# Transformer block: cross-attention, self-attention and a top-two mixture of experts

A Trainium2 kernel in raw Bass, and a series of changes to it. Each change is traced through the code, then its result is given.

The kernel runs one loop of `NSLOT` slots on `pe`, `act` and `vector`, while `sync` and `pool` loop over the `NCH` = 104 chunks of context. Each of the first `NCH` slots handles one chunk of cross-attention, and the function `tile` places step d of token tile t in slot 29 + 26t + d, so the self-attention of the first three tiles is threaded between the chunks and that of the fourth follows them. Projections rotate through two PSUM banks `pj`: `projections` lists their uses in order, `take` waits until the use two before has been read, and `vector` counts the reads in `proj_read`. One SBUF buffer, `wqt` (also called `wot`), holds `wq` first and then in turn the weights `wo`, `aq` and `ap_`, which `sync` reloads behind counts that `pe` raises. All order between engines comes from explicit semaphores, and the expert layers follow after the slots.

## The inputs

The reference program's inputs, by name, type and shape:

~~~text
x: float32 [8, 64, 512]
ctx_1024: float32 [8, 1601, 512]
L0_xattn_Wq: float32 [512, 512]
L0_xattn_bq: float32 [512]
L0_xattn_Wk: float32 [512, 512]
L0_xattn_bk: float32 [512]
L0_xattn_Wv: float32 [512, 512]
L0_xattn_bv: float32 [512]
L0_xattn_Wo: float32 [512, 512]
L0_xattn_bo: float32 [512]
L0_attn_Wk: float32 [512, 64]
L0_attn_Wv: float32 [512, 64]
L0_attn_Wq: float32 [8, 512, 64]
L0_attn_Wp: float32 [512, 512]
L0_attn_bp: float32 [512]
L0_ffn_rW: float32 [512, 8]
L0_ffn_rb: float32 [8]
L0_ffn_W1: float32 [8, 512, 2048]
L0_ffn_b1: float32 [8, 2048]
L0_ffn_W2: float32 [8, 2048, 512]
L0_ffn_b2: float32 [8, 512]
L0_ffn_sW1: float32 [2, 512, 2048]
L0_ffn_sb1: float32 [2, 2048]
L0_ffn_sW2: float32 [2, 2048, 512]
L0_ffn_sb2: float32 [2, 512]
~~~

## The kernel

This version passes the check below. Parts that the changes do not touch are left out, as marked.

~~~python
from contextlib import ExitStack
import concourse.bass as bass
from concourse import mybir
F32 = mybir.dt.float32
F32R = mybir.dt.float32r
BF16 = mybir.dt.bfloat16
U32 = mybir.dt.uint32
I32 = mybir.dt.int32
ALU = mybir.AluOpType
ACT = mybir.ActivationFunctionType
AX = mybir.AxisListType
P = 128
D = 512
NB = 8
NQ = 64
SKV = 1601
PARTS = [(0, 256), (256, 256), (512, 256), (768, 256), (1024, 256), (1280, 321)]
NPT = len(PARTS)
WID = 322
EPS = 1e-5
XSCALE = float(32) ** -0.5
ASCALE = float(512) ** -0.5
NE = 8
HID = 2048
NPART = NPT * NB
PER = 13
NCH = PER * NB
VR = 4
NR = 9
NBLK = 15
STEPS = ((0, (("w",),)), (2, (("turn",),)), (3, (("q",),)), (4, (("kv",),)), (5, (("sc",),)), (8, (("pt",),)),
         (9, (("o", 0), ("o", 1))), (10, (("pr",),)))
NSLOT = NCH + 14
def first(i):
    return PER * (i // NPT) + 2 * (i % NPT)
def chunks_of(i):
    return 3 if i % NPT == NPT - 1 else 2
def width(i):
    return PARTS[i % NPT][1]
def chunk(n):
    b, r = divmod(n, PER)
    q = min(r // 2, NPT - 1)
    k = r - 2 * q
    return b * NPT + q, k, min(P, PARTS[q][1] - k * P)
def key_groups(slot):
    early, late = [], []
    for i in range(1, NPART):
        f = first(i - 1)
        if chunks_of(i - 1) == 2:
            early += [(i, 0)] * (slot == f) + [(i, 2)] * (slot == f + 1)
            late += [(i, 1)] * (slot == f) + [(i, 3)] * (slot == f + 1)
        else:
            early += [(i, 0)] * (slot == f) + [(i, 2)] * (slot == f + 1) + [(i, 3)] * (slot == f + 2)
            late += [(i, 1)] * (slot == f)
    return early, late
def ending(slot, lag):
    b, r = divmod(slot - (PER - 1) - lag, PER)
    return b if r == 0 and 0 <= b < NB else None
def tile(slot, d):
    t, r = divmod(slot - (2 * PER + 3) - d, 2 * PER)
    return t if r == 0 and 0 <= t < 4 else None
def norm(l, t):
    return t if l == 0 else 4 + 2 * t + l - 1
def projections():
    uses = [("k", 0, g) for g in range(4)] + [("v", 0), ("v", 1)]
    for n in range(NSLOT):
        early, late = key_groups(n)
        for d, what in STEPS:
            if tile(n, d) is not None:
                uses += [w[:1] + (tile(n, d),) + w[1:] for w in what]
# ... lines 71 to 74 left out
        uses += [("k", i, g) for i, g in late]
        if n + 2 < NCH:
            uses.append(("v", n + 2))
    return uses
def build(nc, x, ctx0, ctx1, ctx2, ctx3, ctx4, ctx5, wq, bq, wk, bk, wv, bv, wo, bo, ak, av, aq, ap_, abp, rw, rb,
# ... lines 80 to 82 left out
    with st:
        def sb(name, shape, dt=F32):
            return st.enter_context(nc.sbuf_tensor(name, shape, dt))
        bank = [st.enter_context(nc.psum_tensor(f"bank{i}", [P, 512], F32)) for i in range(4)]
        po = st.enter_context(nc.psum_tensor("po", [P, 2048], F32))
# ... lines 88 to 121 left out
        V2 = sb("V2", [P, P])
        mx = sb("mx", [P, 8])
        rs = sb("rs", [P, 8])
        Q2 = oT = xa
        pT = xaT[:, :, :].rearrange("p c k -> p (c k)")
        smv = sm[:].rearrange("p (a s) -> p a s", s=64)
        hr = (sm, xa)
        wT = pT[0:10, :]
        b1r = K2[:, :, :].rearrange("p a k -> p (a k)")[:, 0:16 * NBLK].rearrange("p (k j) -> p k j", j=16)
        part1 = ExitStack()
        def sb1(name, shape, dt=F32):
            return part1.enter_context(nc.sbuf_tensor(name, shape, dt))
# ... lines 134 to 142 left out
        va = sb1("va", [P, VR, 2 * D], F32R)
        wqt = sb1("wqt", [P, 4, D])
        wot = wqt
        qc = sb1("qc", [P, 4, D])
        qbh = sb1("qbh", [P, 2, 4, 256], F32R)
# ... lines 148 to 163 left out
        G = sb("G", [P, 2, 4, P], BF16)
# ... lines 165 to 167 left out
        GT = sb("GT", [P, 2, 4, P], F32R)
# ... lines 169 to 171 left out
        tif = sb("tif", [P, 4, 8])
        pr = sb("pr", [P, 4, 4])
        wts = sb("wts", [P, 4, 10])
        oh = sb("oh", [P, 2, 4, 8])
# ... lines 176 to 189 left out
        def sb3(name, shape, dt=F32):
            return part3.enter_context(nc.sbuf_tensor(name, shape, dt))
# ... lines 192 to 201 left out
        GA = xT[:, 0, :].rearrange("p (t k) -> p t k", t=4)
        GB = xT[:, 1, :].rearrange("p (t k) -> p t k", t=4)
# ... lines 204 to 209 left out
        names = (
            "wk_in wv_in wq_in wo_in aq_in ap_in x_in bk_in small_in ctx0_in ctx1_in out_in "
            "k_pe v_pe s_pe p_pe d_pe wo_pe xt_pe q_pe xa_pe q2_pe kv_pe s2_pe pt_pe o_pe pr_pe gate_pe pos_pe wt_pe ga_pe gt_pe gc_pe "
            "hu_pe dn_pe y_pe ru_pe rd_pe sc_pe end_pe "
            "wkh_act wvh_act ch_act kh_act t_act vh_act ln_act ex_act qh_act out_act rstd_act xt_act q_act "
            "exp_act xh_act gap_act wT_act ge_act wh_act gw_act rg_act yh_act "
            "pad_dve eps_dve iota_dve idb_dve wkl_dve wvl_dve cl_dve bqs_dve xr_dve proj_read f_dve sh_dve sl_dve "
            "ql_dve out_dve cr_dve bn_dve xn_dve xa_dve xt_dve sm_dve nrm_dve xl_dve rt_dve hd_dve "
            "wl_dve xg_dve wc_dve y_dve rh_dve yl_dve sum_dve "
            "const_pool mask_pool iota_pool qz_pool sel_pool cl_pool da_pool k2_pool bp_pool wl_pool xb_pool"
        ).split()
        s = {n: st.enter_context(nc.semaphore(n)) for n in names}
        ring_in = [st.enter_context(nc.semaphore(f"ring{i}_in")) for i in range(NR)]
        b1_in = [st.enter_context(nc.semaphore(f"b1_{k}_in")) for k in range(NBLK)]
# ... lines 224 to 228 left out
        def unit_shared(e_, q, kind):
            return 8 * e_ + 2 * q + kind
        def unit_routed(k, q, kind):
            return 16 + 8 * k + 4 * kind + q
        def unit_split(m):
            return m if m < 16 else unit_routed(*divmod(m - 16, 4), 1)
        def slot(n):
            return (n + 2) % NR
        def ring_value(n):
            return 16 * ((n + 2) // NR + 1)
        RT_GATES, RT_DIFF, RT_SEL8, RT_W, RT_INT, RT_POS, RT_ALL, RT_BLOCK = 1, 10, 14, 21, 37, 39, 41, 12
        def g_value(k):
            return RT_ALL + RT_BLOCK * (k + 1)
        def v_hi(n, kn):
            return bass.AP(tensor=va, offset=2 * D * (n % VR), ap=[[2 * D * VR, kn], [544, 2], [64, 8], [1, 32]])
        def v_lo(n, kn):
            return bass.AP(tensor=va, offset=2 * D * (n % VR) + 32, ap=[[2 * D * VR, kn], [480, 2], [64, 8], [1, 32]])
        def v_read(n, kn):
            return pj[use["v", n] % 2][0:kn, :].rearrange("p (x e d) -> p e x d", x=8, e=2)
        def s_part(n, kn, l):
            return sa[0:kn, n % 2, :].rearrange("p (e x l q) -> p e x l q", e=2, x=8, l=2)[:, :, :, l, :]
        def t_read(n, kn):
            return tt[0:kn, n % 2, :].rearrange("p (x e q) -> p e x q", x=8, e=2)
        def gathered_rows(h, l, lo):
            j, e_ = divmod(h, 2)
            r0 = 64 * j + 32 * (1 - e_ if lo else e_)
            a = po[r0:r0 + 32, 1024 * e_:1024 * e_ + 1024].rearrange("p (g c) -> p g c", g=4)
            return a[:, :, 128 * j + 64 * l:128 * j + 64 * l + 64]
        def ctx_views(i):
            n, u = width(i), i % 2
            return (ctxt[:, u, 0:4 * n].rearrange("p (c k) -> p c k", c=4), cxh[:, u, :, 0:n], cxl[:, u, :, 0:n])
        def sync(e):
            def load_ctx(i):
                n = width(i)
                e.dma_start(ctxt[:, i % 2, 0:4 * n], ctxs[i % NPT][i // NPT]).then_inc(s[f"ctx{i % 2}_in"], 16)
            e.dma_start(wkt, wk).then_inc(s["wk_in"], 16)
            load_ctx(0)
            e.dma_start(bkt[:], bk).then_inc(s["bk_in"], 16)
            e.dma_start(xres[:], x).then_inc(s["x_in"], 16)
            e.dma_start(wvt[:], wv).then_inc(s["wv_in"], 16)
            e.dma_start(wqt[:], wq).then_inc(s["wq_in"], 16)
            load_ctx(1)
            for dst, src in ((bqt[:], bq), (bvt[:], bv), (bot[:], bo), (bpt[:], abp), (rbt[:], rb), (rwt[:], rw),
                             (b1s[:, 0, :], b1[8]), (b1s[:, 1, :], b1[9]), (b2t[:], b2), (akt[:], ak), (avt[:], av)):
                e.dma_start(dst, src).then_inc(s["small_in"], 16)
            e.wait_ge(s["cl_dve"], 1)
            load_ctx(2)
            e.wait_ge(s["cl_pool"], 1)
            load_ctx(3)
            e.wait_ge(s["q_pe"], 4)
            e.dma_start(wot[:], wo).then_inc(s["wo_in"], 16)
            for n in range(NCH):
                for i in range(4, NPART):
                    if first(i - 3) - 2 == n:
                        e.wait_ge(s["cl_pool"], i - 2)
                        load_ctx(i)
                t = tile(n, 0)
                if t is not None:
                    e.wait_ge(s["wo_pe"], t + 1)
                    e.dma_start(wqt[:], aq).then_inc(s["aq_in"], 16)
                t = tile(n, 3)
                if t is not None:
                    e.wait_ge(s["q2_pe"], t + 1)
                    e.dma_start(wqt[:], ap_).then_inc(s["ap_in"], 16)
                t = tile(n, 10)
                if t is not None:
                    e.wait_ge(s["pr_pe"], t + 1)
                    e.dma_start(wot[:], wo).then_inc(s["wo_in"], 16)
            def load_shared(n):
                e_, r = divmod(n, 8)
                q, kind = divmod(r, 2)
                e.dma_start(ring[:, slot(n), :], (w1, w2)[kind][8 + e_, q]).then_inc(ring_in[slot(n)], 16)
            def wait_slot(n):
                m = n - NR
                if m < 3:
                    e.wait_ge(s["wl_pool"], m + 1)
                elif m < 16:
                    e.wait_ge(s["wl_dve"], m - 2)
                else:
                    k, r = divmod(m - 16, 8)
                    kind, q = divmod(r, 4)
                    if kind == 0:
                        e.wait_ge(s["ru_pe"], 4 * k + q + 1)
                    else:
                        e.wait_ge(s["wl_dve"], 16 + 4 * k + q - 2)
            e.wait_ge(s["k_pe"], 4 * NPART)
            e.wait_ge(s["v_pe"], NCH)
            e.dma_start(aqt, aq).then_inc(ring_in[0], 16)
            e.dma_start(apt, ap_).then_inc(ring_in[1], 16)
            for n in range(5):
                load_shared(n)
            e.wait_ge(s["s_pe"], 2 * NCH)
            for n in range(5, 7):
                load_shared(n)
            e.wait_ge(s["q2_pe"], 4)
            load_shared(7)
            e.wait_ge(s["pr_pe"], 4)
            load_shared(8)
            for n in range(9, 16):
# ... lines 328 to 348 left out
        def pool(e):
# ... lines 350 to 382 left out
            def context_lo(i):
                src, hi, lo = ctx_views(i)
                e.wait_ge(s["ch_act"], i + 1)
                e.tensor_tensor(lo, src, hi.bitcast(F32), ALU.subtract).then_inc(s["cl_pool"], 1)
            def sums(n):
                kn, w, y = chunk(n)[2], n % 2, (n // PER) % 2
                e.wait_ge(s["sl_dve"], n + 1)
                if n:
                    e.wait_ge(s["da_pool"], n)
                if n % PER == 0:
                    if n >= 2 * PER:
                        e.wait_ge(s["d_pe"], n // PER - 1)
                    else:
                        e.wait_ge(s["q_pe"], 4)
# ... lines 397 to 400 left out
            def biased(t):
                e.wait_ge(s["xa_dve"], t + 1)
                e.tensor_tensor(xres[:, t, :], xres[:, t, :], bpt[:], ALU.add).then_inc(s["bp_pool"], 1)
            e.memset(K2[:], 0.0).then_inc(s["k2_pool"], 1)
            context_lo(1)
            for n in range(NCH):
                for i in range(2, NPART):
                    if first(i - 1) - 2 == n:
# ... lines 409 to 411 left out
                if t is not None and t < 3:
                    biased(t)
            e.wait_ge(s["wo_pe"], 4)
            biased(3)
            for m in range(3):
# ... lines 417 to 430 left out
        def pe(e):
            def warm(n, dst):
                for _ in range(n):
                    e.matmul(dst[:, 0:P], identb[:], identb[:], start=True, stop=True, skip_group_check=True)
            def take(*what):
                u = use[what]
                if u >= 2:
                    e.wait_ge(s["proj_read"], u - 1)
                return pj[u % 2]
# ... lines 440 to 466 left out
            def scores(n):
                i, k, kn = chunk(n)
                u, b = i % 2, i // NPT
                if n % PER == 0:
                    e.wait_ge(s["qh_act"], 4 * b + 4)
                    e.wait_ge(s["ql_dve"], 4 * b + 4)
# ... lines 473 to 485 left out
            def weighted(n):
                kn, w, b = chunk(n)[2], n % 2, n // PER
                head, tail = n % PER == 0, n % PER == PER - 1
                e.wait_ge(s["sl_dve"], n + 1)
                e.wait_ge(s["proj_read"], use["v", n] + 1)
# ... lines 491 to 497 left out
            def denominators(b):
                dst = take("d", b)
                e.wait_ge(s["da_pool"], PER * b + PER)
                if b == 0:
                    e.wait_ge(s["sel_pool"], 5)
# ... lines 503 to 506 left out
            def output(t):
                dst = take("w", t)
                e.wait_ge(s["cr_dve"], 12 * (2 * t + 1) + 12)
                e.wait_ge(s["wo_in"], 16 * (t + 1))
                for kk in range(4):
                    m = e.matmul(dst[:], cT[:, kk, :], wot[:, kk, :], start=(kk == 0), stop=(kk == 3))
                m.then_inc(s["wo_pe"], 1)
            def turn(l, t, dst):
                e.wait_ge(s["xn_dve"], 2 * l + t + 1)
                for c in range(4):
                    m = e.transpose(dst[:, c * P:(c + 1) * P], xn[:, t, c * P:(c + 1) * P], ident[:])
                m.then_inc(s["xt_pe"], 1)
            def gate(t):
                for c in range(4):
                    m = e.matmul(bank[2][:, 8 * t:8 * t + 8], xT[:, c, P * t:P * t + P], rwt[:, c, :],
                                 start=(c == 0), stop=(c == 3))
                return m
            def turn_rows(t):
                dst = take("turn", t)
                e.wait_ge(s["xa_dve"], t + 1)
                for c in range(4):
                    m = e.transpose(dst[:, c * P:(c + 1) * P], xa[:, c * P:(c + 1) * P], ident[:])
                m.then_inc(s["xa_pe"], 1)
            def self_queries(t):
                dst, w = take("q", t), wqt if t < 3 else aqt
                e.wait_ge(s["proj_read"], use["turn", t] + 1)
                if t < 3:
                    e.wait_ge(s["aq_in"], 16 * (t + 1))
                else:
                    e.wait_ge(ring_in[0], 16)
                for h in range(4):
                    for c in range(4):
                        m = e.matmul(dst[:, P * h:P * h + P], w[:, c, P * h:P * h + P], xaT[:, c, :],
                                     start=(c == 0), stop=(c == 3))
                m.then_inc(s["q2_pe"], 1)
            def self_keys(t):
                dst = take("kv", t)
                if t == 0:
                    e.wait_ge(s["small_in"], 176)
                for c in range(4):
                    e.matmul(dst[:, 0:P], akt[:, c, :], xaT[:, c, :], start=(c == 0), stop=(c == 3))
                for c in range(4):
                    m = e.matmul(dst[:, P:2 * P], xaT[:, c, :], avt[:, c, :], start=(c == 0), stop=(c == 3))
                m.then_inc(s["kv_pe"], 1)
            def self_scores(t):
                dst = take("sc", t)[:].rearrange("p (r m b s) -> p r m b s", r=2, m=2, b=2)
                e.wait_ge(s["proj_read"], use["kv", t] + 1)
                for b in range(2):
                    for mp in range(2):
                        c0 = 256 * b + 128 * mp
                        m = e.matmul(dst[:, :, mp, b, :], Q2[:, c0:c0 + 128], K2[:, :, 64 * b:64 * b + 64],
                                     start=True, stop=True)
                m.then_inc(s["s2_pe"], 1)
            def turn_attention(t):
                dst = take("pt", t)
                e.wait_ge(s["nrm_dve"], 2 * t + 2)
                for hp in range(4):
                    m = e.transpose(dst[:, P * hp:P * hp + P], sm[:, P * hp:P * hp + P], ident[:])
                m.then_inc(s["pt_pe"], 1)
            def attended(t):
                for b in range(2):
                    dst = take("o", t, b)
                    r = slice(64 * b, 64 * b + 64)
                    e.wait_ge(s["proj_read"], use["pt", t] + 1)
                    e.matmul(dst[:], V2[r, :], pT[r, :], start=True, stop=True).then_inc(s["o_pe"], 1)
            def self_output(t):
                dst, w = take("pr", t), wqt if t < 3 else apt
                e.wait_ge(s["proj_read"], use["o", t, 1] + 1)
                if t < 3:
                    e.wait_ge(s["ap_in"], 16 * (t + 1))
                else:
                    e.wait_ge(ring_in[1], 16)
                for hp in range(4):
                    m = e.matmul(dst[:], oT[:, P * hp:P * hp + P], w[:, hp, :], start=(hp == 0), stop=(hp == 3))
                m.then_inc(s["pr_pe"], 1)
            e.wait_ge(s["idb_dve"], 1)
            warm(30, bank[7])
# ... lines 584 to 587 left out
            for t in range(4):
                turn(0, t, bank[2 + t])
            e.wait_ge(s["wq_in"], 16)
            e.wait_ge(s["xt_act"], 2)
            e.wait_ge(s["xt_dve"], 2)
            for g in range(4):
                dst = bank[(6, 7, 2, 3)[g]]
                for c in range(4):
                    m = e.matmul(dst[:], wqt[:, c, g * P:(g + 1) * P], xT[:, c, :], start=(c == 0), stop=(c == 3))
                m.then_inc(s["q_pe"], 1)
            for n in range(NSLOT):
                early, late = key_groups(n)
                if n == NCH + 3:
                    e.wait_ge(s["f_dve"], 2 * NCH)
                    warm(40, bank[2])
                elif n > NCH + 4:
                    e.wait_ge(s["out_dve"], 8 * NB)
                    warm(16, bank[7])
                if tile(n, 0) is not None:
                    output(tile(n, 0))
                if tile(n, 2) is not None:
                    turn_rows(tile(n, 2))
                if tile(n, 3) is not None:
                    self_queries(tile(n, 3))
                if tile(n, 4) is not None:
                    self_keys(tile(n, 4))
                if tile(n, 5) is not None:
                    self_scores(tile(n, 5))
                if tile(n, 8) is not None:
                    turn_attention(tile(n, 8))
                if tile(n, 9) is not None:
                    attended(tile(n, 9))
                if tile(n, 10) is not None:
                    self_output(tile(n, 10))
                if n == NCH + 3:
                    e.wait_ge(s["out_dve"], 8 * NB)
                    for t in range(3):
                        turn(2, t, bank[2 + t])
                if n == NCH + 9:
                    e.wait_ge(s["xt_act"], 5)
                    for t in range(3):
                        gate(t)
                if n < NCH:
                    scores(n)
                for i, g in early:
                    keys(i, g)
                if ending(n, 2) is not None:
                    denominators(ending(n, 2))
                if 1 <= n < NCH + 1 and (n - 1) % PER:
                    weighted(n - 1)
                for i, g in late:
                    keys(i, g)
                if n + 2 < NCH:
                    values(n + 2)
                if 1 <= n < NCH + 1 and (n - 1) % PER == 0:
                    weighted(n - 1)
            turn(2, 3, bank[3])
            e.wait_ge(s["xt_act"], 6)
            gate(3).then_inc(s["gate_pe"], 1)
# ... lines 647 to 789 left out
        def act(e):
# ... lines 791 to 799 left out
            def keys_hi(i, g):
# ... lines 801 to 806 left out
                e.activation(kh[:, u, g, 0:n], pj[use["k", i, g] % 2][:, 0:n], ACT.Identity,
                             bias=bkt[:, g:g + 1]).then_inc(s["kh_act"], 1)
            def values_hi(n):
                kn = chunk(n)[2]
                e.wait_ge(s["v_pe"], n + 1)
                if n >= VR:
                    e.wait_ge(s["p_pe"], n - VR + 1)
                e.copy(v_hi(n, kn), v_read(n, kn)).then_inc(s["vh_act"], 1)
            def queries_hi(b, h):
                r = slice(32 * h, 32 * h + 32)
                if b == 0 and h == 0:
                    e.wait_ge(s["q_act"], 4)
                    e.wait_ge(s["qz_pool"], 2)
                if b >= 2 and h == 0:
                    e.wait_ge(s["s_pe"], 2 * PER * (b - 1))
                e.copy(qbh[r, b % 2, :, 64 * h:64 * h + 64], qc[r, :, 64 * b:64 * b + 64]).then_inc(s["qh_act"], 1)
            def root(l, t):
                e.wait_ge(s["bn_dve"], 2 * norm(l, t) + 2)
                e.activation(sd[:, t:t + 1], mv[:, t, 1:2], ACT.Ln, bias=epsb[:, 0:1]).then_inc(s["rstd_act"], 1)
                e.wait_ge(s["rstd_act"], 2 * norm(l, t) + 1)
                e.activation(rstd[:, t:t + 1], sd[:, t:t + 1], ACT.Exp, scale=-0.5).then_inc(s["rstd_act"], 1)
            def turned(l, t, src):
                e.wait_ge(s["xt_pe"], 2 * l + t + 1)
                e.copy(xT[:, :, t * P:(t + 1) * P],
                       src[:].rearrange("p (c k) -> p c k", c=4)).then_inc(s["xt_act"], 1)
            def split_hi(t):
                e.wait_ge(s["xt_act"], 2 + t + 1)
                e.copy(xTh[:, :, t * P:(t + 1) * P], xT[:, :, t * P:(t + 1) * P]).then_inc(s["xh_act"], 1)
            def batch_low(b):
                e.wait_ge(s["p_pe"], PER * b + PER)
                if b:
                    e.wait_ge(s["out_dve"], 8 * b)
                for h in range(4):
                    e.copy(lows[32 * h:32 * h + 32, :, :], gathered_rows(h, 0, True)).then_inc(s["out_act"], 1)
# ... lines 841 to 846 left out
            for t in range(4):
                root(0, t)
            keys_hi(0, 0)
            keys_hi(0, 1)
# ... lines 851 to 861 left out
            for g in range(4):
                e.wait_ge(s["q_pe"], g + 1)
                e.activation(qc[:, g, :], bank[(6, 7, 2, 3)[g]][:], ACT.Identity, bias=bqs[:, g:g + 1],
                             scale=XSCALE).then_inc(s["q_act"], 1)
            for h in range(4):
                queries_hi(0, h)
            for n in range(NSLOT):
                early, late = key_groups(n)
                if 1 <= n < NCH - 1:
                    values_hi(n + 1)
                if n < NCH:
                    w, kn = n % 2, chunk(n)[2]
                    if n >= 2:
# ... lines 875 to 879 left out
                    e.wait_ge(s["t_act"], 2 * n + 2)
                    e.activation(tt[0:kn, w, :], tt[0:kn, w, :], ACT.Ln, bias=1.0).then_inc(s["ln_act"], 1)
                for i, g in early:
                    keys_hi(i, g)
                if n < NCH:
                    e.wait_ge(s["ln_act"], n + 1)
                    e.activation(tt[0:kn, w, :], tt[0:kn, w, :], ACT.Exp, scale=-1.0).then_inc(s["ex_act"], 1)
                for i, g in late:
                    keys_hi(i, g)
                if ending(n, 1) is not None:
                    batch_low(ending(n, 1))
                for i in range(2, NPART):
                    if first(i - 1) - 2 == n:
                        context_hi(i)
                b, h = divmod(n + 5, PER)
                if 0 < b < NB and h < 4:
                    queries_hi(b, h)
                if tile(n, 0) is not None:
                    root(1, tile(n, 0))
                if n == NCH + 3:
                    e.wait_ge(s["wo_pe"], 4)
                    for t in range(3):
                        turned(2, t, bank[2 + t])
                        split_hi(t)
                for half in range(2):
                    t = tile(n, 5 + half)
                    if t is not None:
                        e.wait_ge(s["sm_dve"], 2 * t + 2)
                        for a in range(4 * half, 4 * half + 4):
                            m = e.activation(smv[:, a, :], smv[:, a, :], ACT.Exp, bias=mx[:, a:a + 1],
                                             accum_out=rs[:, a:a + 1])
                        m.then_inc(s["exp_act"], 1)
                if tile(n, 10) is not None:
                    root(2, tile(n, 10))
            for m in range(3):
                e.wait_ge(ring_in[slot(m)], ring_value(m))
                e.copy(wsh[:, m, :], ring[:, slot(m), :]).then_inc(s["wh_act"], 1)
            turned(2, 3, bank[3])
            split_hi(3)
            e.wait_ge(s["rt_dve"], RT_DIFF)
            e.activation(pr[:, :, 1], pr[:, :, 0], ACT.Exp).then_inc(s["gap_act"], 1)
            def weights_hi(m):
                un = unit_split(m)
                e.wait_ge(ring_in[slot(un)], ring_value(un))
                wait_weights(e, m)
                e.copy(wsh[:, m % 3, :], ring[:, slot(un), :]).then_inc(s["wh_act"], 1)
            for n in range(35):
                if n < 32:
                    e.wait_ge(s["hu_pe"], n + 1)
                    if n >= 2:
                        e.wait_ge(s["hd_dve"], 2 * (n - 2) + 2)
                    e_, j = divmod(n, 16)
                    e.activation(hr[n % 2][:], bank[n % 2][:], ACT.Gelu,
                                 bias=b1s[:, e_, j:j + 1]).then_inc(s["ge_act"], 1)
                if n == 3:
                    e.wait_ge(s["wt_pe"], 1)
# ... lines 936 to 945 left out
            def routed(k):
                y = k % 2
                for q in range(4):
# ... lines 949 to 956 left out
                    for jj in range(4):
                        j = 4 * q + jj
                        m = e.activation(hg[:, q % 2, P * jj:P * jj + P], bank[q % 2][:, P * jj:P * jj + P], ACT.Gelu,
                                         bias=b1r[:, k, j:j + 1])
                    m.then_inc(s["rg_act"], 1)
                weights_hi(16 + 4 * k + 3)
# ... lines 963 to 978 left out
        def splits_at(n):
            out_ = [m for m in range(3, 16) if (m - 3) % 2 == 0 and 4 * ((m - 3) // 2) + 3 == n]
            return out_ + [m for m in range(3, 16) if (m - 3) % 2 == 1 and 4 * ((m - 3) // 2) + 6 == n]
# ... lines 982 to 992 left out
        def vector(e):
            def keys_lo(i, g):
                u, n = i % 2, width(i)
                e.wait_ge(s["kh_act"], 4 * i + g + 1)
                e.scalar_tensor_tensor(kl[:, u, g, 0:n], pj[use["k", i, g] % 2][:, 0:n], bkt[:, g:g + 1],
                                       kh[:, u, g, 0:n].bitcast(F32), ALU.add,
                                       ALU.subtract).then_inc(s["proj_read"], 1)
            def values_lo(n):
                kn = chunk(n)[2]
                e.wait_ge(s["vh_act"], n + 1)
                e.tensor_tensor(v_lo(n, kn), v_read(n, kn), v_hi(n, kn).bitcast(F32), ALU.subtract).then_inc(s["proj_read"], 1)
            def queries_lo(b, h):
                r = slice(32 * h, 32 * h + 32)
                e.wait_ge(s["qh_act"], 4 * b + h + 1)
                e.tensor_tensor(qbl[r, b % 2, :, 64 * h:64 * h + 64], qc[r, :, 64 * b:64 * b + 64],
                                qbh[r, b % 2, :, 64 * h:64 * h + 64].bitcast(F32),
                                ALU.subtract).then_inc(s["ql_dve"], 1)
            def weights(n, hb):
                kn, w, r = chunk(n)[2], n % 2, slice(512 * hb, 512 * hb + 512)
                e.wait_ge(s["ex_act"], n + 1)
                e.scalar_tensor_tensor(tt[0:kn, w, r], scb[hb][0:kn, :], 0.0, tt[0:kn, w, r], ALU.max,
                                       ALU.add).then_inc(s["f_dve"], 1)
            def weights_hi(n):
                kn = chunk(n)[2]
                e.wait_ge(s["f_dve"], 2 * n + 2)
                if n >= 2:
                    e.wait_ge(s["p_pe"], n - 1)
                e.tensor_copy(s_part(n, kn, 0), t_read(n, kn)).then_inc(s["sh_dve"], 1)
            def weights_lo(n):
                kn = chunk(n)[2]
                e.wait_ge(s["sh_dve"], n + 1)
                e.tensor_tensor(s_part(n, kn, 1), t_read(n, kn), s_part(n, kn, 0).bitcast(F32),
                                ALU.subtract).then_inc(s["sl_dve"], 1)
            def stats_of(l, t):
                e.bn_stats(stats[:, t, :], xres[:, t, :]).then_inc(s["bn_dve"], 1)
                e.wait_ge(s["bn_dve"], 2 * norm(l, t) + 1)
                e.bn_aggr(mv[:, t, :], stats[:, t, :]).then_inc(s["bn_dve"], 1)
            def rows(l, t):
                e.wait_ge(s["rstd_act"], 2 * norm(l, t) + 2)
                e.tensor_scalar(xa[:] if l == 1 else xn[:, t, :], xres[:, t, :], mv[:, t, 0:1], rstd[:, t:t + 1],
                                ALU.subtract, ALU.mult).then_inc(s["xa_dve" if l == 1 else "xn_dve"], 1)
            def turned(l, t, src):
                e.wait_ge(s["xt_pe"], 2 * l + t + 1)
                e.tensor_copy(xT[:, :, t * P:(t + 1) * P],
                              src[:].rearrange("p (c k) -> p c k", c=4)).then_inc(s["xt_dve"], 1)
            def rows_turned(t):
                e.wait_ge(s["xa_pe"], t + 1)
                e.tensor_copy(pT, pj[use["turn", t] % 2][:]).then_inc(s["proj_read"], 1)
            def self_queries(t):
                e.wait_ge(s["q2_pe"], t + 1)
                e.tensor_copy(Q2[:].rearrange("p (b h t) -> p b h t", b=2, h=4),
                              pj[use["q", t] % 2][:].rearrange("p (h b t) -> p b h t", b=2, h=4)).then_inc(s["proj_read"], 1)
            def self_keys(t):
                src = pj[use["kv", t] % 2]
                e.wait_ge(s["kv_pe"], t + 1)
                if t == 0:
                    e.wait_ge(s["k2_pool"], 1)
                for j in range(2):
                    e.tensor_copy(K2[64 * j:64 * j + 64, j, :], src[64 * j:64 * j + 64, 0:P])
                e.tensor_copy(V2[:], src[:, P:2 * P]).then_inc(s["proj_read"], 1)
            def masked(t):
                if t == 0:
                    e.wait_ge(s["mask_pool"], 3)
                e.wait_ge(s["s2_pe"], t + 1)
                e.scalar_tensor_tensor(smv, pj[use["sc", t] % 2][:].rearrange("p (a s) -> p a s", s=64), ASCALE,
                                       mask[:].unsqueeze(1).to_broadcast([P, 8, 64]), ALU.mult,
                                       ALU.add).then_inc(s["proj_read"], 1)
                e.wait_ge(s["proj_read"], use["sc", t] + 1)
                e.tensor_reduce(mx[:], smv, AX.X, ALU.max).then_inc(s["sm_dve"], 1)
                e.wait_ge(s["sm_dve"], 2 * t + 1)
                e.tensor_scalar(mx[:], mx[:], -1.0, None, ALU.mult).then_inc(s["sm_dve"], 1)
            def softmax(t):
                e.wait_ge(s["exp_act"], 2 * t + 2)
                e.reciprocal(rs[:], rs[:]).then_inc(s["nrm_dve"], 1)
                e.wait_ge(s["nrm_dve"], 2 * t + 1)
                e.tensor_tensor(smv, smv, rs[:].unsqueeze(2).to_broadcast([P, 8, 64]), ALU.mult).then_inc(s["nrm_dve"], 1)
            def attention_turned(t):
                e.wait_ge(s["pt_pe"], t + 1)
                e.tensor_copy(pT, pj[use["pt", t] % 2][:]).then_inc(s["proj_read"], 1)
            def attended(t):
                ov = oT[:].rearrange("p (h b t) -> p h b t", h=4, b=2)
                for b in range(2):
                    e.wait_ge(s["o_pe"], 2 * t + b + 1)
                    src = pj[use["o", t, b] % 2][:].rearrange("p (h x t) -> p h x t", h=4, x=2)
                    for x_ in range(2):
                        q = slice(64 * x_, 64 * x_ + 64)
                        m = e.tensor_copy(ov[q, :, b, :], src[q, :, x_, :])
                    m.then_inc(s["proj_read"], 1)
            def self_output(t):
                e.wait_ge(s["pr_pe"], t + 1)
                e.wait_ge(s["bp_pool"], t + 1)
                e.tensor_tensor(xres[:, t, :], pj[use["pr", t] % 2][:], xres[:, t, :],
                                ALU.add).then_inc(s["proj_read"], 1)
            def split_lo(t):
                e.wait_ge(s["xh_act"], t + 1)
                c = slice(t * P, (t + 1) * P)
                e.tensor_tensor(xTl[:, :, c], xT[:, :, c], xTh[:, :, c].bitcast(F32), ALU.subtract).then_inc(s["xl_dve"], 1)
# ... lines 1090 to 1103 left out
            def denominators(b):
                e.wait_ge(s["d_pe"], b + 1)
                if b:
                    e.wait_ge(s["cr_dve"], 12 * b)
                e.tensor_copy(rden, pj[use["d", b] % 2][:, 0:256]).then_inc(s["proj_read"], 1)
            def normalised(b, g):
# ... lines 1110 to 1115 left out
                if b >= 2:
                    e.wait_ge(s["wo_pe"], b // 2)
                e.tensor_tensor(cU[:, y, g, :], cU[:, y, g, :], rd, ALU.mult).then_inc(s["cr_dve"], 1)
                e.wait_ge(s["cr_dve"], 12 * b + 3 * g + 2)
                e.tensor_tensor(cT[:, g, 64 * y:64 * y + 64], cU[:, y, g, :], bvt[:, g, :],
                                ALU.add).then_inc(s["cr_dve"], 1)
            def output(t):
                e.wait_ge(s["wo_pe"], t + 1)
                e.tensor_tensor(xres[:, t, :], pj[use["w", t] % 2][:], xres[:, t, :],
                                ALU.add).then_inc(s["proj_read"], 1)
# ... lines 1126 to 1164 left out
            for n in range(NSLOT):
                early, late = key_groups(n)
                if 1 <= n < NCH - 1:
                    values_lo(n + 1)
                t = tile(n, 0)
                if t is not None:
                    if t == 3:
                        e.wait_ge(s["d_pe"], NB)
                        for t_ in range(3):
                            rows(2, t_)
                    if t == 0:
                        e.wait_ge(s["xr_dve"], 4)
                    output(t)
                    e.wait_ge(s["proj_read"], use["w", t] + 1)
                    stats_of(1, t)
                if tile(n, 1) is not None:
                    rows(1, tile(n, 1))
                if tile(n, 2) is not None:
                    rows_turned(tile(n, 2))
                if tile(n, 3) is not None:
                    self_queries(tile(n, 3))
                if tile(n, 4) is not None:
                    self_keys(tile(n, 4))
                if tile(n, 5) is not None:
                    masked(tile(n, 5))
                if tile(n, 7) is not None:
                    softmax(tile(n, 7))
                if tile(n, 8) is not None:
                    attention_turned(tile(n, 8))
                if tile(n, 9) is not None:
                    attended(tile(n, 9))
                t = tile(n, 10)
                if t is not None:
                    self_output(t)
                    e.wait_ge(s["proj_read"], use["pr", t] + 1)
                    stats_of(2, t)
                if n in (NCH + 5, NCH + 7, NCH + 9):
                    split_lo((n - NCH - 5) // 2)
                for i, g in early:
                    keys_lo(i, g)
                if ending(n, 2) is not None:
                    denominators(ending(n, 2))
                if n < NCH:
                    weights(n, 0)
                    weights(n, 1)
                for i, g in late:
                    keys_lo(i, g)
                if ending(n, 1) is not None:
                    batch_out(ending(n, 1))
                for lag in (2, 3):
                    if ending(n, lag) is not None:
                        for g in (2 * lag - 4, 2 * lag - 3):
                            normalised(ending(n, lag), g)
                if n < NCH:
                    weights_hi(n)
                    weights_lo(n)
                b, h = divmod(n + 5, PER)
                if 0 < b < NB and h < 4:
                    queries_lo(b, h)
# ... lines 1224 to 1226 left out
            def step(instruction):
                instruction.then_inc(s["rt_dve"], 1)
                count[0] += 1
                e.wait_ge(s["rt_dve"], count[0])
# ... lines 1231 to 1235 left out
            for t in range(4):
                step(e.max_index(tidx[:, t, :], top[:, t, :], gates[:, t, :]))
            step(e.tensor_tensor(pr[:, :, 0], top[:, :, 1], top[:, :, 0], ALU.subtract))
            step(e.tensor_copy(tif[:], tidx[:]))
            for n_ in range(2):
# ... lines 1241 to 1243 left out
            e.wait_ge(s["gap_act"], 1)
            step(e.tensor_scalar(pr[:, :, 2], pr[:, :, 1], 1.0, None, ALU.add))
            step(e.reciprocal(pr[:, :, 2], pr[:, :, 2]))
            step(e.tensor_tensor(pr[:, :, 3], pr[:, :, 2], pr[:, :, 1], ALU.mult))
            for n_ in range(2):
                step(e.tensor_tensor(ohw[:, n_, :, :], oh[:, n_, :, :],
                                     pr[:, :, 2 + n_:3 + n_].to_broadcast([P, 4, 8]), ALU.mult))
            step(e.memset(wts[:], 0.5))
            step(e.tensor_tensor(wts[:, :, 0:8], ohw[:, 0, :, :], ohw[:, 1, :, :], ALU.add))
# ... lines 1253 to 1275 left out
            def build_G(k):
# ... lines 1277 to 1286 left out
                step(e.scalar_tensor_tensor(b_, gsk[:, y, :, :], 128.0, a_, ALU.is_lt, ALU.mult))
                step(e.tensor_tensor(a_, b_, pr[:, :, 2:4].rearrange("p t n -> p n t"), ALU.mult))
                step(e.tensor_tensor(c_, wk_[:, 0, 0, :], wk_[:, 0, 1, :], ALU.add))
                step(e.tensor_copy(wb[:, y, :, 0], c_))
# ... lines 1291 to 1293 left out
            def weights_split(m):
                e.wait_ge(s["wh_act"], m + 1)
                e.tensor_tensor(wsl[:, m % 3, :], ring[:, slot(unit_split(m)), :], wsh[:, m % 3, :].bitcast(F32),
                                ALU.subtract).then_inc(s["wl_dve"], 1)
            def gathered(k):
                y = k % 2
                e.wait_ge(s["ga_pe"], k + 1)
                if k >= 2:
                    e.wait_ge(s["ru_pe"], 4 * (k - 2) + 4)
                e.tensor_copy(xg[:, y, :, :], bank[3][:].rearrange("p (c k) -> p c k", c=4)).then_inc(s["xg_dve"], 1)
# ... lines 1304 to 1371 left out
def kernel(**inputs):
# ... lines 1373 to 1377 left out
    def rows(w):
        return c(w.reshape(4, P, -1).transpose(1, 0, 2))
    def spread(v):
        return c(np.broadcast_to(v.reshape(1, -1), (P, v.size)))
# ... lines 1382 to 1390 left out
    arrays["bv"] = c(np.broadcast_to(a["L0_xattn_bv"].reshape(4, P).T[:, :, None], (P, 4, 64)))
    arrays["wo"] = rows(a["L0_xattn_Wo"].T)
    arrays["bo"] = spread(a["L0_xattn_bo"])
    arrays["ak"] = rows(np.concatenate([a["L0_attn_Wk"]] * 2, axis=1))
# ... lines 1395 to 1408 left out
    args = {k: nc.dram_tensor("in_" + k, v.shape, mybir.dt.from_np(v.dtype), kind="ExternalInput").ap()
            for k, v in arrays.items()}
    o = nc.dram_tensor("out_0", (4, P, D), F32, kind="ExternalOutput").ap()
# ... lines 1412 to 1415 left out
~~~

## The check

Each version is built for the chip and then run in the instruction-level simulator with its race detector on. The run must end, and the outputs must be finite and agree with the reference within bounds. A version can fail by a data race (a PSUM bank conflict among them), a semaphore race, a deadlock, NaN or inf, wrong values, a read of memory that it has not written, or a refusal by the build. The simulator fills memory that was never written with NaN and refuses most reads of bytes that still belong to an earlier tile.

## Change 1, to the kernel above

~~~diff
--- before.py
+++ after.py
@@ -1062,7 +1062,7 @@
                 e.wait_ge(s["sm_dve"], 2 * t + 1)
                 e.tensor_scalar(mx[:], mx[:], -1.0, None, ALU.mult).then_inc(s["sm_dve"], 1)
             def softmax(t):
-                e.wait_ge(s["exp_act"], 2 * t + 2)
+                e.wait_ge(s["exp_act"], t + 1)
                 e.reciprocal(rs[:], rs[:]).then_inc(s["nrm_dve"], 1)
                 e.wait_ge(s["nrm_dve"], 2 * t + 1)
                 e.tensor_tensor(smv, smv, rs[:].unsqueeze(2).to_broadcast([P, 8, 64]), ALU.mult).then_inc(s["nrm_dve"], 1)
~~~

The change lowers the count of `exp_act` that `softmax(t)` waits for from `2 * t + 2` to `t + 1`. Two things are to be checked: whether `vh_act`, awaited in `values_lo` before `softmax`, orders tiles 0 to 2 behind both `Exp` halves, and whether for tile 3 the wait at `t + 1` still places `reciprocal` after every write of `rs` and `smv`.

In slot n `vector` opens with `values_lo(n + 1)`, which waits for `vh_act` at n + 2, and `act` raises that count with `values_hi(n + 1)` at the head of its own slot n. The `Exp` halves of tiles 0 to 2 stand in slots 34 and 35, 60 and 61, 86 and 87; `softmax` stands in 36, 62 and 88. The TensorE page of the Trainium skill states that ACT is strict FIFO, and `values_hi` of those slots is queued behind both halves. Tiles 0 to 2 stay ordered.

Tile 3 has its halves in slots 112 and 113 and `softmax` in 114. `values_lo` runs under `1 <= n < NCH - 1`, so its last slot is 102. Three tiles have left `exp_act` at 6, and the wait for 4 passes at once. Between `masked(3)` and `softmax(3)` stands `split_lo(2)`, whose `xh_act` comes from `act`'s slot 107.

Thus `reciprocal` writes all of `rs` while tile 3's activations, held only by `sm_dve` at 8, write it through `accum_out=rs[:, a:a + 1]`. Nothing orders the two writes in either direction.

Verdict: it fails with a data race.

Result: the version failed with a data race.

~~~text
RaceCondition: Single-core race (core 0)
WRITE(rs) without proper synchronization with prior op WRITE(rs) which is DVE instruction #1029, but this WRITE is only synchronized with DVE instructions through #1027.
Prior Instruction I-13339 : DVE Reciprocal wait:S[exp_act]>=4 out=[dt.float32@rs_set:[[8, 128], [1, 8]]] in=[dt.float32@rs_set:[[8, 128], [1, 8]]]  update:S[nrm_dve]++1
Current Instruction I-16644 : ACT Activation wait:S[sm_dve]>=8 out=[dt.float32@sm_set:[[512, 128], [1, 64]], dt.float32@rs_set:[[8, 128], [1, 1]]] in=[dt.float32@sm_set:[[512, 128], [1, 64]], dt.float32@mx_set:[[8, 128], [1, 1]], 1, 0] func=ActivationFunctionType.Exp 
~~~

## Change 2, to the kernel above

~~~diff
--- before.py
+++ after.py
@@ -28,9 +28,9 @@
 VR = 4
 NR = 9
 NBLK = 15
-STEPS = ((0, (("w",),)), (2, (("turn",),)), (3, (("q",),)), (4, (("kv",),)), (5, (("sc",),)), (8, (("pt",),)),
-         (9, (("o", 0), ("o", 1))), (10, (("pr",),)))
-NSLOT = NCH + 14
+STEPS = ((0, (("w",),)), (2, (("turn",),)), (3, (("q",),)), (4, (("kv",),)), (5, (("sc",),)), (7, (("pt",),)),
+         (8, (("o", 0), ("o", 1))), (9, (("pr",),)))
+NSLOT = NCH + 13
 def first(i):
     return PER * (i // NPT) + 2 * (i % NPT)
 def chunks_of(i):
@@ -282,18 +282,19 @@
                     if first(i - 3) - 2 == n:
                         e.wait_ge(s["cl_pool"], i - 2)
                         load_ctx(i)
-                t = tile(n, 0)
-                if t is not None:
-                    e.wait_ge(s["wo_pe"], t + 1)
-                    e.dma_start(wqt[:], aq).then_inc(s["aq_in"], 16)
-                t = tile(n, 3)
-                if t is not None:
-                    e.wait_ge(s["q2_pe"], t + 1)
-                    e.dma_start(wqt[:], ap_).then_inc(s["ap_in"], 16)
-                t = tile(n, 10)
-                if t is not None:
-                    e.wait_ge(s["pr_pe"], t + 1)
-                    e.dma_start(wot[:], wo).then_inc(s["wo_in"], 16)
+                if n < NCH - PER:
+                    t = tile(n, 0)
+                    if t is not None:
+                        e.wait_ge(s["wo_pe"], t + 1)
+                        e.dma_start(wqt[:], aq).then_inc(s["aq_in"], 16)
+                    t = tile(n, 3)
+                    if t is not None:
+                        e.wait_ge(s["q2_pe"], t + 1)
+                        e.dma_start(wqt[:], ap_).then_inc(s["ap_in"], 16)
+                    t = tile(n, 9)
+                    if t is not None:
+                        e.wait_ge(s["pr_pe"], t + 1)
+                        e.dma_start(wot[:], wo).then_inc(s["wo_in"], 16)
             def load_shared(n):
                 e_, r = divmod(n, 8)
                 q, kind = divmod(r, 2)
@@ -613,12 +614,12 @@
                     self_keys(tile(n, 4))
                 if tile(n, 5) is not None:
                     self_scores(tile(n, 5))
+                if tile(n, 7) is not None:
+                    turn_attention(tile(n, 7))
                 if tile(n, 8) is not None:
-                    turn_attention(tile(n, 8))
+                    attended(tile(n, 8))
                 if tile(n, 9) is not None:
-                    attended(tile(n, 9))
-                if tile(n, 10) is not None:
-                    self_output(tile(n, 10))
+                    self_output(tile(n, 9))
                 if n == NCH + 3:
                     e.wait_ge(s["out_dve"], 8 * NB)
                     for t in range(3):
@@ -1062,7 +1063,7 @@
                 e.wait_ge(s["sm_dve"], 2 * t + 1)
                 e.tensor_scalar(mx[:], mx[:], -1.0, None, ALU.mult).then_inc(s["sm_dve"], 1)
             def softmax(t):
-                e.wait_ge(s["exp_act"], 2 * t + 2)
+                e.wait_ge(s["exp_act"], t + 1)
                 e.reciprocal(rs[:], rs[:]).then_inc(s["nrm_dve"], 1)
                 e.wait_ge(s["nrm_dve"], 2 * t + 1)
                 e.tensor_tensor(smv, smv, rs[:].unsqueeze(2).to_broadcast([P, 8, 64]), ALU.mult).then_inc(s["nrm_dve"], 1)
@@ -1187,13 +1188,13 @@
                     self_keys(tile(n, 4))
                 if tile(n, 5) is not None:
                     masked(tile(n, 5))
+                if tile(n, 6) is not None:
+                    softmax(tile(n, 6))
                 if tile(n, 7) is not None:
-                    softmax(tile(n, 7))
+                    attention_turned(tile(n, 7))
                 if tile(n, 8) is not None:
-                    attention_turned(tile(n, 8))
-                if tile(n, 9) is not None:
-                    attended(tile(n, 9))
-                t = tile(n, 10)
+                    attended(tile(n, 8))
+                t = tile(n, 9)
                 if t is not None:
                     self_output(t)
                     e.wait_ge(s["proj_read"], use["pr", t] + 1)
~~~

The change moves the self-attention tail a slot earlier in `STEPS`, `pe` and `vector`, shortens `NSLOT`, guards the `wqt` loads in `sync`, and has `softmax` wait for `exp_act` at `t + 1`. Two things are to be checked: whether `act` still reaches `root(2, 3)` within `NSLOT`, and whether `exp_act` at `t + 1` means that all eight `Exp` activations of tile `t` are done.

In `act`, `root(2, t)` still stands under `tile(n, 10)`, which for tile 3 is slot 107 + 10 = 117. `NSLOT` is now 104 + 13 = 117, so the last slot is 116 and `root(2, 3)` is never issued. `rows(2, 3)` waits for `rstd_act` at 2 * 11 + 2 = 24, and the eleven other roots leave it at 22. That is a fault, but it is met only after the slots of tile 3.

`act` keeps `for half in range(2)`: columns 0 to 3 of `rs` are written in slot 34 for tile 0 and columns 4 to 7 in slot 35, with one increment of `exp_act` each. `softmax(0)` now stands in slot 35 and waits for 1, which the first half alone supplies.

The other wait that `vector` passes in slot 35 ahead of `softmax(0)` is `values_lo(36)` on `vh_act` at 37. `act` raises that at the head of its slot 35, before the chunk's `Ln` and `Exp` and before the second half. So `reciprocal` reads all eight columns of `rs` when columns 4 to 7 have not received their first sums.

Verdict: it reads memory that it has not written, or goes out of bounds.

Result: the version read memory that it had not written, or went out of bounds.

~~~text
RuntimeError: Attempt to read data for sbuf tensor rs (id: 41) accessed memory that's partially uninitialized
~~~

## Change 3, to the kernel above

~~~diff
--- before.py
+++ after.py
@@ -282,18 +282,19 @@
                     if first(i - 3) - 2 == n:
                         e.wait_ge(s["cl_pool"], i - 2)
                         load_ctx(i)
-                t = tile(n, 0)
-                if t is not None:
-                    e.wait_ge(s["wo_pe"], t + 1)
-                    e.dma_start(wqt[:], aq).then_inc(s["aq_in"], 16)
-                t = tile(n, 3)
-                if t is not None:
-                    e.wait_ge(s["q2_pe"], t + 1)
-                    e.dma_start(wqt[:], ap_).then_inc(s["ap_in"], 16)
-                t = tile(n, 10)
-                if t is not None:
-                    e.wait_ge(s["pr_pe"], t + 1)
-                    e.dma_start(wot[:], wo).then_inc(s["wo_in"], 16)
+                if n < NCH - PER:
+                    t = tile(n, 0)
+                    if t is not None:
+                        e.wait_ge(s["wo_pe"], t + 1)
+                        e.dma_start(wqt[:], aq).then_inc(s["aq_in"], 16)
+                    t = tile(n, 3)
+                    if t is not None:
+                        e.wait_ge(s["q2_pe"], t + 1)
+                        e.dma_start(wqt[:], ap_).then_inc(s["ap_in"], 16)
+                    t = tile(n, 9)
+                    if t is not None:
+                        e.wait_ge(s["pr_pe"], t + 1)
+                        e.dma_start(wot[:], wo).then_inc(s["wo_in"], 16)
             def load_shared(n):
                 e_, r = divmod(n, 8)
                 q, kind = divmod(r, 2)
~~~

The change makes `sync` wait for `pr_pe` and reload `wo` at `tile(n, 9)`, with `self_output` left at `tile(n, 10)`, and limits the three `wqt` reloads to `n < NCH - PER`. Two things are to be checked: whether `pe` can reach `self_output` without any `load_ctx` queued behind that wait, and whether `wo_in` still reaches `16 * (t + 1)` for every `output(t)`.

`sync` now waits for `pr_pe` at 1 in slot 38, while `pe` issues `self_output(0)` at the head of slot 39. The first load queued behind that wait is `load_ctx(22)`, since `first(19) - 2` is 39; parts 20 and 21 left in slots 34 and 37. Through slot 38 the furthest `keys` and `values` of `pe` belong to part 18. `act`, which calls `context_hi(i)` in slot `first(i - 1) - 2`, reaches part 20 in slot 39 and part 22 only in slot 43. So `pe` gets to `self_output(0)` while `sync` is parked, and the arrangement repeats every 26 slots and twelve parts.

The `wo` reloads fall in slots 38, 64 and 90, all below `NCH - PER` = 91. With the load before the loop they bring `wo_in` to 64, and `output(t)` awaits 16, 32, 48 and 64. The `aq` reloads end at slot 81 and the `ap_` reloads at 84, three each, as the `t < 3` waits need. `wot` is `wqt`, and every `wo` reload follows `pr_pe` at t + 1, so `self_output(t)` has finished reading the buffer.

Verdict: it passes the check.

Result: the version passed the check.
